# A change to a kernel

A Trainium2 kernel in raw Bass. Each change is traced through the code before it is run; then its result is given, and at the end why.

## The inputs

From the reference program:

~~~python
kernel_name = 'mk_adaln_d4_jaxref_r8_15a42c'
~~~

The reference program's inputs, by name, type and shape:

~~~text
L0_attn_x: float32 [16, 256, 256]
L0_attn_log_decay: float32 [16]
L0_attn_Wq: float32 [256, 256]
L0_attn_Wk: float32 [256, 256]
L0_attn_Wv: float32 [256, 256]
L0_attn_Wo: float32 [256, 256]
L0_attn_Wg1: float32 [256, 16]
L0_attn_Wg2: float32 [16, 256]
L0_attn_norm_w: float32 [256]
L0_ffn_lut: float32 [16]
L0_ffn_gate_idx: int32 [688, 256]
L0_ffn_up_idx: int32 [688, 256]
L0_ffn_down_idx: int32 [256, 688]
L0_c: float32 [16, 256]
L0_wmod: float32 [256, 1536]
L1_attn_Wq: float32 [256, 256]
L1_attn_Wk: float32 [256, 256]
L1_attn_Wv: float32 [256, 256]
L1_attn_Wo: float32 [256, 256]
L1_attn_lq1: float32 [8]
L1_attn_lk1: float32 [8]
L1_attn_lq2: float32 [8]
L1_attn_lk2: float32 [8]
L1_ffn_gate_w: float32 [8, 256]
L1_ffn_expert_w: float32 [8, 256, 256]
L1_ffn_expert_b: float32 [8, 256]
L1_c: float32 [16, 256]
L1_wmod: float32 [256, 1536]
L2_attn_B: float32 [128, 256]
L2_attn_C: float32 [256, 128]
L2_attn_D: float32 [256]
L2_ffn_weight: float32 [256, 256]
L2_ffn_lora_A: float32 [8, 16, 256]
L2_ffn_lora_B: float32 [8, 256, 16]
L2_ffn_router_w: float32 [8, 256]
L2_c: float32 [16, 256]
L2_wmod: float32 [256, 1536]
L3_attn_w_qkv: float32 [256, 768]
L3_attn_w_out: float32 [256, 256]
L3_attn_decay_param: float32 [16]
L3_ffn_select_weight: float32 [8, 256, 8]
L3_ffn_select_mean_diff: float32 [8, 256]
L3_ffn_imp_center: float32 [8]
L3_ffn_imp_slope: float32 [8]
L3_ffn_lora_update: float32 [8, 256, 8]
L3_ffn_lora_degen: float32 [8, 256, 8]
L3_ffn_bias_w: float32 [8, 256]
L3_ffn_debias_w: float32 [8, 256]
L3_c: float32 [16, 256]
L3_wmod: float32 [256, 1536]
~~~

## The kernel

This version passes the check below. Parts that the changes do not touch are left out, as marked.

~~~python
import math
from contextlib import ExitStack
import numpy as np
import concourse.bass as bass
from concourse import mybir
F32 = mybir.dt.float32
F32R = mybir.dt.float32r
BF16 = mybir.dt.bfloat16
I32 = mybir.dt.int32
ALU = mybir.AluOpType
ACT = mybir.ActivationFunctionType
AX = mybir.AxisListType
P = 128
B = 16
T = 256
TT = T // P
D = 256
KH = D // P
# ... lines 19 to 21 left out
HEADS = 16
HD = D // HEADS
# ... lines 24 to 30 left out
E = 8
NS = 64
# ... lines 33 to 52 left out
        self.sem, self.base, self.per = sem, base, per
# ... lines 54 to 60 left out
class Signals:
    def __init__(self, sig):
        self.stat_raw, self.stat, self.rstd_raw, self.rstd, self.xn = \
            sig("stat_raw"), sig("stat"), sig("rstd_raw"), sig("rstd"), sig("xn")
        self.xT, self.h, self.hfree, self.y, self.x = \
            sig("xT"), sig("h"), sig("hfree"), sig("y"), sig("x")
        self.acc, self.acc0, self.att, self.ax = \
            sig("acc"), sig("acc0"), sig("att"), sig("ax")
        self.bias_ps, self.clip, self.den_ps, self.e, self.ed = \
# ... lines 70 to 77 stand in the diff
        self.max_ps, self.mparts, self.ms, self.msplit, self.mx = \
            sig("max_ps"), sig("mparts"), sig("ms"), sig("msplit"), sig("mx")
        self.n_ps, self.num, self.o, self.oT, self.og = \
            sig("n_ps"), sig("num"), sig("o"), sig("oT"), sig("og")
        self.ogT, self.ogT_ps, self.oms, self.otok_ps, self.p_ps = \
            sig("ogT"), sig("ogT_ps"), sig("oms"), sig("otok_ps"), sig("p_ps")
        self.bits, self.leaf, self.tree = sig("bits"), sig("leaf"), sig("tree")
        self.parts, self.pick, self.picked, self.prob, self.pv = \
            sig("parts"), sig("pick"), sig("picked"), sig("prob"), sig("pv")
        self.q, self.q_ps, self.qs, self.rden = sig("q"), sig("q_ps"), sig("qs"), sig("rden")
        self.rl, self.rn, self.rn_raw, self.rt, self.scan = \
            sig("rl"), sig("rn"), sig("rn_raw"), sig("rt"), sig("scan")
        self.score, self.se_ps, self.split, self.sq, self.state = \
            sig("score"), sig("se_ps"), sig("split"), sig("sq"), sig("state")
        self.state_ps, self.sumk, self.tk, self.u, self.unit_ps = \
            sig("state_ps"), sig("sumk"), sig("tk"), sig("u"), sig("unit_ps")
        self.v, self.v_ps, self.wx, self.wx_ps, self.y1 = \
            sig("v"), sig("v_ps"), sig("wx"), sig("wx_ps"), sig("y1")
# ... lines 96 to 103 stand in the diff
    for i in range(first, lo):
        slot(Idx(None, i))
    with eng.Fori(lo // 2, hi // 2) as r:
        slot(Idx(r * 2, 0))
        slot(Idx(r * 2, 1))
    for i in range(hi, last + 1):
        slot(Idx(None, i))
def layout(**inputs):
# ... lines 112 to 114 left out
    two = lambda w: np.ascontiguousarray(w.reshape(KH, P, -1).transpose(1, 0, 2))
# ... lines 116 to 118 left out
    ident = np.eye(P, dtype=f)
# ... lines 120 to 147 left out
    out["ident_b"] = ident.astype(bf)
    out["later4"] = np.ascontiguousarray(np.broadcast_to(low.T[:, None], (P, 4, P))).astype(bf)
    out["earlier4"] = np.ascontiguousarray(np.broadcast_to(low[:, None], (P, 4, P))).astype(bf)
    out["no_max"] = np.zeros((3, 16, T), bf)
    out["l1_we"] = np.ascontiguousarray(a["L1_ffn_expert_w"].reshape(E, KH, P, D).transpose(2, 1, 0, 3))
    out["l1_gw"], out["l1_eb"] = two(a["L1_ffn_gate_w"].T), a["L1_ffn_expert_b"]
    out["l2_la"], out["l2_w"] = two(a["L2_ffn_lora_A"].reshape(P, D).T), two(a["L2_ffn_weight"].T)
    out["l2_rw"] = two(a["L2_ffn_router_w"].T)
# ... lines 156 to 172 stand in the diff
    ctx = ExitStack()
    with ctx:
        def sem(name):
            return ctx.enter_context(nc.semaphore(name))
        taken = {}
        def sb(name, shape, dt=F32, stack=ctx):
            taken[stack] = taken.get(stack, 0) + math.prod(shape[1:]) * (2 if dt == BF16 else 4)
            return stack.enter_context(nc.sbuf_tensor(name, shape, dt))
        common = ["stat_raw", "stat", "rstd_raw", "rstd", "xn", "xT", "h", "hfree", "y", "x"]
        per_phase = {
# ... lines 183 to 187 left out
            "L1_ffn": {"logit_ps": 1, "lcopy": 1, "rt": 16, "ed": 1, "e": 1, "g": 1, "gT_ps": 1, "gT": 1,
                       "bias_ps": 1, "acc0": 1, "unit_ps": 7, "acc": 16, "h_hi": 1, "h_lo": 1},
            "L2_ffn": {"logit_ps": 1, "lcopy": 1, "rt": 16, "ed": 1, "e": 1, "g": 1, "gT_ps": 1, "gT": 1,
                       "wx_ps": 1, "wx": 1, "ax": 1, "y_ps": 1},
            "L1_attn": {"q_ps": 1, "k_ps": 1, "q": 1, "k": 1, "v": 1, "split": 2, "parts": 1, "max_ps": 24, "max": 24,
                        "msplit": 6, "mparts": 2, "mT_ps": 2, "mT": 2, "score": 24, "prob": 24, "pv": 8, "oT": 8,
                        "otok_ps": 4, "rl": 4, "u": 4, "att": 1, "sq": 1, "ms": 1, "rn_raw": 1, "rn": 1, "og": 1,
                        "ogT_ps": 1, "ogT": 1, "y_ps": 1},
# ... lines 196 to 202 stand in the diff
        names = common + sorted({n for d in per_phase.values() for n in d})
        sems = {n: sem(n) for n in names}
        ga_in = [sem("ga_in0"), sem("ga_in1")]
        base = {n: 0 for n in names}
        sigs = []
        for p in range(first, last):
            per = {n: 1 for n in common} | per_phase.get(PHASES[p], {})
            sigs.append(Signals(lambda n: Sig(sems[n], base[n], per.get(n, 0))))
# ... lines 211 to 224 left out
        X = sb("X", [P, B, TT, D])
        ident = sb("ident", [P, P])
# ... lines 227 to 229 left out
        hT = [sb(f"hT{i}", [P, KH, T]) for i in range(2)]
# ... lines 231 to 250 left out
        PS = ctx.enter_context(nc.psum_tensor("PS", [P, 8, 512], F32))
        half_set = sem("half_set")
        setup = {n: sem("set_" + n) for n in ("exp", "wo", "decay", "pads", "dexp", "dsum", "ddec",
                                                    "we_hi", "we_lo", "lut_step", "f_ps", "f_step", "f_set", "a_zero", "a_wo", "a_dot", "a_exp", "a_lam",
                                                    "a_pad", "a_one")}
        wbuf = lambda n, shape, k=2, dt=F32: [sb(f"{n}{i}", shape, dt, work) for i in range(k)]
        work = ExitStack()
        we_lo = sb("we_lo", [P, KH, E, D], F32, work)
        work.close()
        work = ExitStack()
        l1_we = sb("l1_we", [P, KH, E, D], F32, work)
        l1_gw = sb("l1_gw", [P, KH, E], F32, work)
        l1_eb = sb("l1_eb", [E, D], F32, work)
        l1_acc = wbuf("l1_acc", [P, TT, D])
        work.close()
        work = ExitStack()
        l2_la, l2_w = sb("l2_la", [P, KH, P], F32, work), sb("l2_w", [P, KH, D], F32, work)
        l2_rw, l2_lb = sb("l2_rw", [P, KH, E], F32, work), sb("l2_lb", [P, D], F32, work)
        l2_sel = sb("l2_sel", [E, P], F32, work)
        l2_ax = wbuf("l2_ax", [P, T])
# ... lines 271 to 289 stand in the diff
        l2_dd_set = sem("l2_dd_set")
        ffn_size = max(taken[w] for w in taken if w is not ctx)
        beyond = ffn_size - 4 * (2 * KH * INTER + FT * D)
        work = ExitStack()
        wmod = [sb(f"wmod{i}", [P, KH, SECTIONS * D], F32, work) for i in range(LAYERS)]
        g_out = [sb(f"g_out{i}", [B, 2, D], F32, work) for i in range(LAYERS)]
        work.close()
        work = ExitStack()
# ... lines 298 to 304 left out
        work = ExitStack()
# ... lines 306 to 328 left out
        gate = wbuf("l0_gate", [P, TT, D])
        work.close()
        work = ExitStack()
# ... lines 332 to 354 left out
        before = taken[work] + 9 * 1024 - here
        work = ExitStack()
        sb("before", [P, before // 4], F32, work)
        act_sb, hid = wbuf("l0f_act", [P, T], 3), wbuf("l0f_hid", [P, T], 3)
# ... lines 359 to 362 left out
        work = ExitStack()
# ... lines 364 to 367 left out
        work = ExitStack()
# ... lines 369 to 375 left out
        l3_sk, l3_kv, l3_skv, l3_qs = (sb("l3_" + n, [P, KH, T], F32, work) for n in ("sk", "kv", "skv", "qs"))
# ... lines 377 to 405 left out
        def ln_rstd(pool, pl, s, b):
# ... lines 407 to 409 left out
            pool.tensor_tensor(rs[b.par][:, :], mv[b.par][:, :, 1], eps[:, 0:TT], ALU.add).then_inc(s.rstd_raw.sem, 1)
# ... lines 411 to 429 left out
        def modulate(act, pl, s, b):
            sub = first + pl
            act.wait_ge(*s.xT(b))
            if has(pl, b - 2):
                act.wait_ge(*s.hfree(b - 2))
            for kh in range(KH):
                last_ = act.activation(hT[b.par][:, kh, :], PS[:, 0, kh * T:(kh + 1) * T], ACT.Identity,
                                       bias=modT[:, sub, 0, kh, bass.ds(b.n, 1)],
# ... lines 438 to 450 left out
        def add_to_x(pool, pl, s, b):
            pool.wait_ge(*s.y(b))
            pool.tensor_tensor(xb(b), xb(b), y_sb[b.par][:, :, :], ALU.add).then_inc(s.x.sem, 1)
# ... lines 454 to 469 left out
        def ahead(step, eng, pl, i, k):
            b = i + k
            if b.reg is not None or b.off < B:
                if b.ok and (b.reg is not None or b.off >= begun.get((step, pl), 0)):
                    step(eng, pl, sigs[pl], b)
            elif i.off < B and pl + 1 < len(sigs) and b.off - B < depth(step, pl + 1):
                step(eng, pl + 1, sigs[pl + 1], Idx(None, b.off - B))
                begun[step, pl + 1] = b.off - B + 1
# ... lines 478 to 482 left out
        def mod_tensor(pe):
            pe.wait_ge(const_in, 16 * n_const)
            pe.wait_ge(M["silu"], 1)
            for i in range(LAYERS):
# ... lines 487 to 494 left out
                for sub in range(2):
                    for c in range(2):
                        for m in range(KH):
                            at = ((sub * 2 + c) * KH + m) * B
# ... lines 499 to 511 left out
        def mod_vector(dve):
            for i in range(LAYERS):
# ... lines 514 to 526 left out
                dve.scalar_tensor_tensor(g_out[i][:, :, :], twice, -1.0, size, ALU.add, ALU.mult).then_inc(M["ga"], 1)
# ... lines 528 to 531 left out
                dve.tensor_scalar(to[:, :, 1, :], cols[:, :, 1, :], 1.0, None, ALU.add).then_inc(M["col"], 1)
                if i == 0:
                    early(ln_stats, dve)
                    early(ln_apply, dve)
                    if first == 0:
                        dve.wait_ge(setup["exp"], 1)
                        dve.tensor_tensor(l0_decay[:, :, :], l0_decay[:, :, :],
                                          causal[:, :].unsqueeze(1).broadcast_to([P, HEADS, T]), ALU.mult).then_inc(setup["decay"], 1)
# ... lines 540 to 545 left out
        def bank(i, rows=P):
            return PS[0:rows, i, :]
        JOBS = [(m, r, first_) for m in range(KH) for first_ in (True, False) for r in range(4)]
        N_JOBS = len(JOBS)
        def l0a_tensor(pe, pl, s):
# ... lines 551 to 559 left out
            def project_q(b):
                pe.wait_ge(*s.h(b))
                if (b - 1).ok:
                    pe.wait_ge(*s.gate(b - 1))
# ... lines 564 to 580 left out
            def project_g1(b):
# ... lines 582 to 584 left out
                last_.then_inc(s.hfree.sem, 1)
            def project_gate(b):
# ... lines 587 to 591 left out
                last_.then_inc(s.gate_ps.sem, 1)
# ... lines 593 to 643 left out
            def out(b):
# ... lines 645 to 649 left out
                last_.then_inc(s.y_ps.sem, 1)
# ... lines 651 to 686 left out
        def l0a_scalar(act, pl, s):
# ... lines 688 to 698 left out
            def slot(i):
# ... lines 700 to 710 left out
                if i.ok:
# ... lines 712 to 718 left out
                    act.wait_ge(*s.hfree(i))
                    if d.ok:
                        act.wait_ge(*s.gate_ps(d))
                    act.activation(g1T[i.par][:, :], PS[0:HD, 2, 0:T], ACT.Copy).then_inc(s.kg.sem, 1)
                ahead(modulate, act, pl, i, 1)
                if d.ok:
                    act.wait_ge(*s.ogT_ps(d))
                    if (d - 1).ok:
                        act.wait_ge(*s.y_ps(d - 1))
# ... lines 728 to 930 left out
        def l0f_vector(dve, pl, s):
# ... lines 932 to 938 left out
            def slot(i):
# ... lines 940 to 942 left out
                if i.ok:
                    for m in range(FT):
# ... lines 945 to 950 left out
                        dve.tensor_tensor(hid[m % 3][0:r, :], act_sb[m % 3][0:r, :], PS[0:r, 1 + m % 3, T:2 * T],
                                          ALU.mult).then_inc(s.hid.sem, 1)
                        if m == 0 and (i - 2).ok:
                            dve.wait_ge(*s.y_ps(i - 2))
                        if m == 0:
                            ahead(ln_apply, dve, pl, i, 1)
                        dve.wait_ge(*s.hid(i, m + 1))
                        split_hi(dve, hid_parts[i.par][0:r, 0, m, :], hid[m % 3][0:r, :]).then_inc(s.hid_hi.sem, 1)
                        if m == 4 and (i + 1).ok:
                            high_bits(i + 1)
                if (i - 1).ok:
                    dve.wait_ge(*s.y_ps(i - 1))
                    gated(dve, pl, s, i - 1, bank(4).rearrange("p (t d) -> p t d", t=TT))
            slots(dve, slot, -2, (4, 14), B)
        def l0f_pool(pool, pl, s):
# ... lines 966 to 970 left out
            def slot(i):
                ahead(ln_rstd, pool, pl, i, 2)
                if i.ok:
                    for m in range(FT):
                        r = rows_of(m)
                        pool.wait_ge(*s.hid_hi(i, m + 1))
                        pool.tensor_tensor(hid_parts[i.par][0:r, 1, m, :].bitcast(F32R), hid[m % 3][0:r, :], hid_parts[i.par][0:r, 0, m, :],
                                           ALU.subtract).then_inc(s.hid_lo.sem, 1)
# ... lines 979 to 987 left out
        def l3a_tensor(pe, pl, s):
# ... lines 989 to 999 left out
            def denominators(b):
# ... lines 1001 to 1003 left out
                for t in range(TT):
                    for m in range(KH):
                        at = t * HEADS + m * (P // HD)
# ... lines 1007 to 1018 left out
            def out(b):
# ... lines 1020 to 1026 left out
                last_.then_inc(s.y_ps.sem, 1)
# ... lines 1028 to 1042 left out
        def l3a_scalar(act, pl, s):
# ... lines 1044 to 1046 left out
            def elu_parts(i, n, ps, done):
                act.wait_ge(*ps(i))
# ... lines 1049 to 1059 left out
            def slot(i):
                if i.ok:
                    elu_parts(i, 0, s.q_ps, s.eq)
                    elu_parts(i, 1, s.k_ps, s.ek)
                    act.wait_ge(*s.hfree(i))
# ... lines 1065 to 1071 left out
        def l3a_vector(dve, pl, s):
            memory_free(dve, pl)
            def features(i, n, done, ready):
# ... lines 1075 to 1078 left out
                dve.scalar_tensor_tensor(l3_qk[n][:, :, :].rearrange("p k t -> p (k t)"), l3_e[n][:, :], 1.0, l3_r[n][:, :],
                                         ALU.min, ALU.add).then_inc(done.sem, 1)
            def over_den(b):
# ... lines 1082 to 1087 left out
                dve.reciprocal(den, den).then_inc(s.rden.sem, 1)
            def slot(i):
# ... lines 1090 to 1101 left out
                if (i - 2).ok:
                    dve.wait_ge(*s.y_ps(i - 2))
# ... lines 1104 to 1118 left out
            dve.tensor_scalar(l3_dec[:, :], l3_dec[:, :], 1.0, None, ALU.add).then_inc(setup["dsum"], 1)
            dve.wait_ge(setup["dsum"], 1)
            dve.reciprocal(l3_dec[:, :], l3_dec[:, :]).then_inc(setup["ddec"], 1)
            dve.wait_ge(setup["ddec"], 1)
            slots(dve, slot, -2, (6, 14), B + 1)
        def l3a_pool(pool, pl, s):
            memory_free(pool, pl)
            def slot(i):
                ahead(ln_rstd, pool, pl, i, 2)
                if i.ok:
# ... lines 1129 to 1140 left out
                    if (b - 2).ok:
                        pool.wait_ge(*s.y_ps(b - 2))
# ... lines 1143 to 1164 left out
        def route(dve, pl, s, b):
            n = [0]
            def link(ins):
                n[0] += 1
                ins.then_inc(s.rt.sem, 1)
# ... lines 1170 to 1178 left out
            dve.tensor_tensor(rt_d[:, :], rt_m[:, 1, :], rt_m[:, 0, :], ALU.subtract).then_inc(s.ed.sem, 1)
# ... lines 1180 to 1185 left out
            dve.tensor_tensor(rt_g[b.par][:, :, :], rt_o[:, 0], rt_o[:, 1], ALU.add).then_inc(s.g.sem, 1)
        def route_exp(act, pl, s, b):
            act.wait_ge(*s.ed(b))
            if PHASES[first + pl] == "L3_ffn":
                act.activation(l3_ee[:, :, :], l3_ez[:, :, :], ACT.Exp).then_inc(s.e.sem, 1)
            else:
                act.activation(rt_e[:, :], rt_d[:, :], ACT.Exp).then_inc(s.e.sem, 1)
        def gates_T(pe, pl, s, b, bk):
            pe.wait_ge(*s.g(b))
            if (b - 1).ok:
                pe.wait_ge(*s.gT(b - 1))
            for t in range(TT):
                last_ = pe.transpose(PS[0:E, bk, t * P:(t + 1) * P], rt_g[b.par][:, t, :], ident[:, :])
            last_.then_inc(s.gT_ps.sem, 1)
        def gates_T_copy(act, pl, s, b, bk):
            act.wait_ge(*s.gT_ps(b))
            act.activation(rt_gT[:, :], PS[0:E, bk, 0:T], ACT.Copy).then_inc(s.gT.sem, 1)
        def l1f_tensor(pe, pl, s):
# ... lines 1204 to 1206 left out
            def slot(i):
                b = i
                if b.ok:
                    for u in range(8):
# ... lines 1211 to 1220 left out
                        last_.then_inc((s.hfree if u == 7 else s.unit_ps).sem, 1)
# ... lines 1222 to 1254 left out
        def l1f_vector(dve, pl, s):
# ... lines 1256 to 1261 left out
            dve.tensor_tensor(we_lo[:, :, :, :].bitcast(F32R), l1_we[:, :, :, :], we_hi[:, :, :, :], ALU.subtract).then_inc(setup["we_lo"], 1)
            def high_bits(b):
                dve.wait_ge(*s.h(b))
                if (b - 2).ok:
                    dve.wait_ge(*s.hfree(b - 2))
                split_hi(dve, h_parts[b.par][:, 0], hT[b.par][:, :, :]).then_inc(s.h_hi.sem, 1)
            def slot(i):
# ... lines 1269 to 1271 left out
                if b.ok:
                    n = 0
                    for q in range(4):
                        for e in range(2):
                            for t in range(TT):
                                if n == 0:
                                    dve.wait_ge(*s.acc0(b))
                                if e == 0:
                                    u = 2 * q + t
                                    if u == 7:
                                        dve.wait_ge(*s.hfree(b))
# ... lines 1283 to 1287 left out
                                dve.scalar_tensor_tensor(l1_acc[b.par][:, t, :], bank(1 + (2 * q + t) % 4)[:, e * D:(e + 1) * D],
                                                         rt_g[b.par][:, t, x_:x_ + 1], l1_acc[b.par][:, t, :],
                                                         ALU.mult, ALU.add).then_inc(s.acc.sem, 1)
# ... lines 1291 to 1318 left out
        def l2f_tensor(pe, pl, s):
            psum_free(pe, pl)
            pe.wait_ge(w_in[5], 16 * len(weights[5]))
            def slot(i):
# ... lines 1323 to 1341 left out
                if b.ok:
# ... lines 1343 to 1346 left out
                    last_.then_inc(s.y_ps.sem, 1)
                if i.ok:
                    for kh in range(KH):
                        last_ = pe.matmul(bank(1)[:, 0:T], l2_la[:, kh, :], h[:, kh, :], start=kh == 0, stop=kh == 1)
                    last_.then_inc(s.hfree.sem, 1)
# ... lines 1352 to 1367 left out
        def l2f_vector(dve, pl, s):
            memory_free(dve, pl)
            def slot(i):
# ... lines 1371 to 1374 left out
                if b.ok:
                    dve.wait_ge(*s.wx(b))
                    dve.wait_ge(*s.hfree(b))
                    if (b - 2).ok:
                        dve.wait_ge(*s.y_ps(b - 2))
                    dve.tensor_tensor(l2_ax[b.par][:, :], bank(1)[:, 0:T], l2_wx[:, :], ALU.mult).then_inc(s.ax.sem, 1)
                ahead(ln_stats, dve, pl, i, 2)
                if b.ok:
                    dve.wait_ge(*s.y_ps(b))
                    gated(dve, pl, s, b, PS[:, 3 + 2 * b.par:5 + 2 * b.par, 0:D])
            slots(dve, slot, -2, (4, 14), B)
# ... lines 1386 to 1397 stand in the diff
                    pe.wait_ge(*s.h(i))
# ... lines 1399 to 1435 stand in the diff
                    for t in range(TT):
# ... lines 1437 to 1518 stand in the diff
                    if (b - 1).ok:
                        dve.wait_ge(*s.y_ps(b - 1))
                    dve.tensor_tensor(l3_zz[:, :], PS[0:NS + E, 7, 0:T], l3_mx[b.par][:, :], ALU.mult).then_inc(s.zz.sem, 1)
                if (i - 1).ok:
                    b = i - 1
                    n = [0]
                    def link(ins):
                        n[0] += 1
                        ins.then_inc(s.tk.sem, 1)
# ... lines 1528 to 1532 left out
                    dve.tensor_scalar(l3_oms[b.par][:, :], rt_m[:, 0, :], -1.0, 1.0, ALU.mult, ALU.add).then_inc(s.oms.sem, 1)
                    dve.tensor_tensor(rt_g[b.par][:, :, :], rt_o[:, 0], rt_m[:, 0, :].unsqueeze(2).broadcast_to([P, TT, E]),
                                      ALU.mult).then_inc(s.g.sem, 1)
                if (i - 2).ok:
                    b = i - 2
                    dve.wait_ge(*s.y_ps(b))
                    if (b - 1).ok:
                        dve.wait_ge(*s.y(b - 1))
                    for t in range(TT):
                        dve.scalar_tensor_tensor(l3_y1[:, t, :], l3_ht[b.par][:, t, :], l3_oms[b.par][:, t:t + 1],
                                                 bank(4)[:, t * D:(t + 1) * D], ALU.mult, ALU.add).then_inc(s.y1.sem, 1)
# ... lines 1544 to 1562 left out
        def l1a_tensor(pe, pl, s):
# ... lines 1564 to 1579 left out
            def project_v(b, t):
# ... lines 1581 to 1585 left out
                if t == TT - 1:
                    last_.then_inc(s.hfree.sem, 1)
# ... lines 1588 to 1653 left out
            def values(b, gg):
# ... lines 1655 to 1659 left out
                at = gg % 2 * T
# ... lines 1661 to 1687 left out
            def out(b):
# ... lines 1689 to 1693 left out
                last_.then_inc(s.y_ps.sem, 1)
# ... lines 1695 to 1733 left out
        def l1a_scalar(act, pl, s):
# ... lines 1735 to 1737 left out
            def copy_maxT(b, half_):
# ... lines 1739 to 1741 left out
                act.activation(maxT[half_][:, :], PS[0:48, 1, :].bitcast(BF16)[:, 0:T], ACT.Copy).then_inc(s.mT.sem, 1)
# ... lines 1743 to 1757 left out
            def slot(i):
                if (i + 1).ok:
                    for n, ps, done, scale in ((1, s.k_ps, s.k, 1.0), (0, s.q_ps, s.q, QK_SCALE)):
                        act.wait_ge(*ps(i + 1))
# ... lines 1762 to 1776 left out
                if (i + 1).ok:
                    act.wait_ge(*s.hfree(i + 1))
# ... lines 1779 to 1793 left out
        def l1a_vector(dve, pl, s):
# ... lines 1795 to 1800 left out
            dve.tensor_reduce(lam[:, 0:2], lam_p[:, :, :], AX.X, ALU.add).then_inc(setup["a_dot"], 1)
# ... lines 1802 to 1805 left out
            def maxima(b, gg):
                for n in range(3):
# ... lines 1808 to 1813 left out
                    dve.tensor_reduce(to, src, AX.X, ALU.max, negate=True).then_inc(s.max.sem, 1)
            def by_token(b):
                for n in range(4):
# ... lines 1817 to 1820 left out
                    dve.reciprocal(rl_, o[:, :, HD]).then_inc(s.rl.sem, 1)
                    dve.wait_ge(*s.rl(b, n + 1))
                    dve.tensor_tensor(l1_t[:, qt, 16 * gh:16 * gh + 16, :], o[:, :, 0:HD],
                                      rl_.unsqueeze(2).broadcast_to([P, 16, HD]), ALU.mult).then_inc(s.u.sem, 1)
            def subtract(b):
# ... lines 1826 to 1829 left out
            def slot(i):
                ahead(ln_stats, dve, pl, i, 3)
                for k in range(8):
# ... lines 1833 to 1838 left out
                    if (i - 1).ok:
# ... lines 1840 to 1842 left out
                        if k == 5:
                            dve.wait_ge(*s.sq(b))
                            dve.tensor_reduce(l1_ms[:, :], l1_sq[:, :, :], AX.X, ALU.add).then_inc(s.ms.sem, 1)
# ... lines 1846 to 1850 left out
                if (i - 1).ok:
                    dve.wait_ge(*s.y_ps(i - 1))
# ... lines 1853 to 1870 left out
        def l1a_pool(pool, pl, s):
# ... lines 1872 to 1875 left out
            def split_qk(b):
                pool.wait_ge(*s.q(b))
                pool.wait_ge(*s.k(b))
                pool.tensor_tensor(qk_rest[:, :, :], qk32[:, :, :], qk_parts[b.par][:, 0, :, :], ALU.subtract).then_inc(s.split.sem, 1)
                pool.wait_ge(*s.split(b, 1))
                pool.tensor_tensor(qk_parts[b.par][:, 1, :, :], qk_rest[:, :, :], zero[:, :].unsqueeze(1).broadcast_to([P, 2, KH * T]), ALU.add).then_inc(s.split.sem, 1)
# ... lines 1882 to 1884 left out
            def split_max(b, half_):
# ... lines 1886 to 1894 left out
                pool.tensor_tensor(part(0), m, nil, ALU.add).then_inc(s.msplit.sem, 1)
                pool.wait_ge(*s.msplit(b, 3 * half_ + 1))
                pool.tensor_tensor(rest, m, part(0), ALU.subtract).then_inc(s.msplit.sem, 1)
                pool.wait_ge(*s.msplit(b, 3 * half_ + 2))
                pool.tensor_tensor(part(1), rest, nil, ALU.add).then_inc(s.msplit.sem, 1)
                pool.wait_ge(*s.msplit(b, 3 * half_ + 3))
                pool.tensor_tensor(part(2), rest, part(1), ALU.subtract).then_inc(s.mparts.sem, 1)
            def slot(i):
# ... lines 1903 to 1907 left out
                if (i - 1).ok:
                    b = i - 1
                    pool.wait_ge(*s.att(b))
                    pool.tensor_tensor(l1_sq[:, :, :], l1_att[:, :, :], l1_att[:, :, :], ALU.mult).then_inc(s.sq.sem, 1)
                    pool.wait_ge(*s.ms(b))
                    pool.tensor_tensor(l1_ms[:, :], l1_ms[:, :], eps_sum1[:, 0:TT * HEADS], ALU.add).then_inc(s.rn_raw.sem, 1)
# ... lines 1914 to 1927 left out
        def l1a_stack_sync(sp, pl, s, i):
# ... lines 1929 to 1934 left out
            for pr in range(2):
# ... lines 1936 to 1942 left out
                sp.dma_start(QS[i.par][r0:r0 + 3, :, pr, :], ins["no_max"]).then_inc(stack_in[i.par], 16)
# ... lines 1944 to 1954 left out
        def l2a_tensor(pe, pl, s):
# ... lines 1956 to 1958 left out
            def slot(i):
# ... lines 1960 to 1968 left out
                if b.ok:
# ... lines 1970 to 1978 left out
                    last_.then_inc(s.hfree.sem, 1)
            slots(pe, slot, -1, (2, 14), B - 1)
        def l2a_scalar(act, pl, s):
            memory_free(act, pl)
            def slot(i):
                if i.ok:
                    act.wait_ge(*s.state_ps(i))
                    if has(0, i - 2):
                        act.wait_ge(*s.hfree(i - 2))
                    act.activation(l2_st[i.par][:, :], PS[:, 1, 0:T], ACT.Tanh).then_inc(s.state.sem, 1)
                ahead(modulate, act, pl, i, 1)
            slots(act, slot, -1, (2, 14), B - 1)
        def l2a_vector(dve, pl, s):
# ... lines 1992 to 1996 left out
            def slot(i):
                ahead(ln_stats, dve, pl, i, 2)
                ahead(ln_apply, dve, pl, i, 1)
                if i.ok:
                    dve.wait_ge(*s.hfree(i))
# ... lines 2002 to 2016 left out
        rows = lambda x: x.partition_broadcast(P)
        tables = [(l0_ld[:, :], rows(ins["l0_ld"])), (l0_age[:, :], ins["l0_age"]), (causal[:, :], ins["causal"])]
        weights = {0: [(l0_w[n][:, :, :], ins["l0_w" + n]) for n in "qkvo"] + [
            (l0_wg1[:, :, :], ins["l0_wg1"]), (l0_wg2[:, :], ins["l0_wg2"]), (rank[:, :, :], ins["rank"]),
            (l0_nw[:, :], ins["l0_nw"]), (l0_side[:, :], ins["l0_side"]), (l0_lut[:, :], rows(ins["l0_lut"]))],
            1: [],
            2: [(l1_w[n][:, :, :], ins["l1_w" + n]) for n in "qkvo"] + [
                (lam_v[:, :, :, :], rows(ins["lam_v"])), (ident_b[:, :], ins["ident_b"]), (later4[:, :, :], ins["later4"]),
                (earlier4[:, :, :], ins["earlier4"])],
# ... lines 2026 to 2035 stand in the diff
        @block.sync
        def _(sp):
            for to, src in consts:
                sp.dma_start(to, src).then_inc(const_in, 16)
            for i in range(LAYERS):
                sp.dma_start(wmod[i][:, :, :], ins["wmod"][i].rearrange("(k p) n -> p k n", p=P)).then_inc(wmod_in[i], 16)
                if i == 0 and first == 0:
                    for to, src in tables:
                        sp.dma_start(to, src).then_inc(table_in, 16)
                if i == 1:
                    sp.dma_start(X[:, 0:4], ins["x"][0:4].rearrange("b t p d -> p b t d")).then_inc(x_in[0], 16)
# ... lines 2047 to 2053 left out
            if first == 0:
                sp.wait_ge(M["col_ps"], LAYERS)
                sp.dma_start(l0_idx[:, :, :], ins["l0_idx"].rearrange("p (b n) -> p b n", b=B)).then_inc(idx_in, 16)
            sp.dma_start(X[:, 4:B], ins["x"][4:B].rearrange("b t p d -> p b t d")).then_inc(x_in[1], 16)
# ... lines 2058 to 2111 left out
def declare_and_build(nc, arrays, first=0, last=8):
    ins = {k[3:]: nc.dram_tensor(k, v.shape, mybir.dt.from_np(v.dtype), kind="ExternalInput").ap() for k, v in arrays.items()}
# ... lines 2114 to 2123 left out
~~~

## The check

Each version is built for the chip and then run in the instruction-level simulator with its race detector on. The run must end, and the outputs must be finite and agree with the reference within bounds. A version can fail by a data race, a semaphore race, a deadlock, NaN or inf, wrong values, a read of memory that it has not written, or a refusal by the build. The simulator fills memory that was never written with NaN and refuses most reads of bytes that still belong to an earlier tile.

## Change 1, to the kernel above

~~~diff
--- before.py
+++ after.py
@@ -70,8 +70,8 @@
             sig("bias_ps"), sig("clip"), sig("den_ps"), sig("e"), sig("ed")
         self.ek, self.eq, self.g, self.gT, self.gT_ps = \
             sig("ek"), sig("eq"), sig("g"), sig("gT"), sig("gT_ps")
-        self.gate, self.gate_ps, self.hid, self.hsq, self.ht = \
-            sig("gate"), sig("gate_ps"), sig("hid"), sig("hsq"), sig("ht")
+        self.gate, self.gate_ps, self.hid, self.hs, self.ht = \
+            sig("gate"), sig("gate_ps"), sig("hid"), sig("hs"), sig("ht")
         self.htok_ps, self.k, self.k_ps, self.kg = sig("htok_ps"), sig("k"), sig("k_ps"), sig("kg")
         self.lcopy, self.logit_ps, self.mT, self.mT_ps, self.max = \
             sig("lcopy"), sig("logit_ps"), sig("mT"), sig("mT_ps"), sig("max")
@@ -96,8 +96,7 @@
         self.kv = sig("kv")
         self.wide, self.wide_ps = sig("wide"), sig("wide_ps")
         self.h_hi, self.h_lo, self.hid_hi, self.hid_lo = sig("h_hi"), sig("h_lo"), sig("hid_hi"), sig("hid_lo")
-        self.y_ps, self.z, self.zT_ps, self.zr, self.zz = \
-            sig("y_ps"), sig("z"), sig("zT_ps"), sig("zr"), sig("zz")
+        self.y_ps, self.zr, self.zz = sig("y_ps"), sig("zr"), sig("zz")
 def slots(eng, slot, first, steady, last):
     lo, hi = steady
     assert lo % 2 == 0 and hi % 2 == 0 and hi > lo
@@ -156,17 +155,13 @@
     out["l2_lb"] = np.ascontiguousarray(a["L2_ffn_lora_B"].transpose(0, 2, 1)).reshape(P, D)
     out["l2_sel"] = (np.arange(E)[:, None] == k[None, :] // (P // E)).astype(f)
     rows = lambda w: w.transpose(1, 0, 2).reshape(D, NS)
-    out["l3_sw"] = two(rows(a["L3_ffn_select_weight"]))
-    out["l3_up"] = two(np.concatenate([rows(a["L3_ffn_lora_update"]), np.zeros((D, E), f)], 1))
-    out["l3_md"], out["l3_db"], out["l3_mdr"] = two(a["L3_ffn_select_mean_diff"].T), two(a["L3_ffn_debias_w"].T), a["L3_ffn_select_mean_diff"]
-    out["l3_cs"] = np.stack([a["L3_ffn_imp_center"], a["L3_ffn_imp_slope"]], 1)
+    out["l3_us"] = two(np.concatenate([rows(a["L3_ffn_lora_update"]), rows(a["L3_ffn_select_weight"])], 1))
+    out["l3_md"], out["l3_db"] = two(a["L3_ffn_select_mean_diff"].T), two(a["L3_ffn_debias_w"].T)
+    out["l3_cs"] = np.stack([a["L3_ffn_imp_center"], a["L3_ffn_imp_slope"]])
     out["l3_dg"] = np.concatenate([a["L3_ffn_lora_degen"].transpose(0, 2, 1).reshape(NS, D), a["L3_ffn_bias_w"]])
     blk = (np.arange(NS)[:, None] // (NS // E) == np.arange(E)[None, :]).astype(f)
-    out["l3_blk"] = np.concatenate([blk, np.zeros((P - NS, E), f)])
-    out["l3_own"] = np.concatenate([blk, np.zeros((E, E), f)])
+    out["l3_blk"] = np.concatenate([blk, blk])
     out["l3_e72"] = np.ascontiguousarray(np.concatenate([blk, np.eye(E, dtype=f)]).T)
-    out["l3_tail"] = (np.arange(NS + E) >= NS).astype(f)[:, None]
-    out["l3_one"] = np.ones((P, E), f)
     out["rank"] = np.broadcast_to(np.arange(E, 0, -1).astype(f), (P, TT, E)).copy()
     return {"in_" + k: v for k, v in out.items()}
 def build(nc, ins, y_out, first=0, last=8):
@@ -196,7 +191,7 @@
             "L3_attn": {"q_ps": 1, "k_ps": 1, "q": 1, "k": 1, "eq": 1, "ek": 1, "v": 1, "kv": 1, "scan": 1, "sumk": 1,
                         "num": 1, "qs": 1, "den_ps": 1, "clip": 1, "rden": 1, "wide": 1, "wide_ps": 1, "o": 1,
                         "y_ps": 1},
-            "L3_ffn": {"p_ps": 1, "htok_ps": 1, "hsq": 1, "sq": 1, "mx": 1, "ht": 1, "n_ps": 1, "zr": 3, "z": 1, "zT_ps": 1,
+            "L3_ffn": {"p_ps": 1, "htok_ps": 1, "hs": 2, "sq": 1, "mx": 1, "ht": 1, "n_ps": 1, "zr": 6,
                        "tk": 7, "ed": 1, "e": 1, "g": 1, "oms": 1, "gT_ps": 1, "gT": 1, "se_ps": 1, "zz": 1, "y_ps": 1, "y1": 2},
             "L2_attn": {"state_ps": 1, "state": 1},
         }
@@ -271,19 +266,17 @@
         l2_wx = sb("l2_wx", [P, T], F32, work)
         work.close()
         work = ExitStack()
-        l3_sw, l3_up = sb("l3_sw", [P, KH, NS], F32, work), sb("l3_up", [P, KH, NS + E], F32, work)
-        l3_md, l3_db, l3_m2 = (sb("l3_" + n, [P, KH, E], F32, work) for n in ("md", "db", "m2"))
-        l3_mdr, l3_mdsq = sb("l3_mdr", [E, D], F32, work), sb("l3_mdsq", [E, D], F32, work)
-        l3_cs, l3_md2 = sb("l3_cs", [E, 2], F32, work), sb("l3_md2", [E, 1], F32, work)
+        l3_us = sb("l3_us", [P, KH, P], F32, work)
+        l3_md, l3_db, l3_m2, l3_mdsq = (sb("l3_" + n, [P, KH, E], F32, work) for n in ("md", "db", "m2", "mdsq"))
+        l3_cs, l3_md2 = sb("l3_cs", [P, 2, E], F32, work), sb("l3_md2", [P, E], F32, work)
         l3_dg = sb("l3_dg", [NS + E, D], F32, work)
         l3_e72 = sb("l3_e72", [E, NS + E], F32, work)
-        l3_blk, l3_own = sb("l3_blk", [P, E], F32, work), sb("l3_own", [NS + E, E], F32, work)
-        l3_tail, l3_one = sb("l3_tail", [NS + E, 1], F32, work), sb("l3_one", [P, E], F32, work)
-        l3_g1, l3_g0 = sb("l3_g1", [NS, E], F32, work), sb("l3_g0", [NS + E, E], F32, work)
-        l3_c1, l3_c0 = sb("l3_c1", [NS, 1], F32, work), sb("l3_c0", [NS + E, 1], F32, work)
-        l3_hsq, l3_sq = sb("l3_hsq", [P, KH, T], F32, work), sb("l3_sq", [P, T], F32, work)
+        l3_blk, l3_ones = sb("l3_blk", [P, E], F32, work), sb("l3_ones", [P, P], F32, work)
+        l3_g01, l3_c01 = sb("l3_g01", [P, E], F32, work), sb("l3_c01", [P, 1], F32, work)
+        l3_sq = sb("l3_sq", [P, T], F32, work)
+        l3_h2, l3_hs = wbuf("l3_h2", [P, TT, D]), wbuf("l3_hs", [P, TT])
         l3_mx, l3_ht, l3_oms = wbuf("l3_mx", [NS + E, T]), wbuf("l3_ht", [P, TT, D]), wbuf("l3_oms", [P, TT])
-        l3_n, l3_z, l3_zz = sb("l3_n", [E, T], F32, work), sb("l3_z", [E, T], F32, work), sb("l3_zz", [NS + E, T], F32, work)
+        l3_n, l3_zz = sb("l3_n", [P, TT, E], F32, work), sb("l3_zz", [NS + E, T], F32, work)
         l3_ez, l3_ee, l3_y1 = sb("l3_ez", [P, TT, E], F32, work), sb("l3_ee", [P, TT, E], F32, work), sb("l3_y1", [P, TT, D], F32, work)
         work.close()
         lut_lo = sb("lut_lo", [P, 2 * KH * INTER + FT * D])
@@ -1386,12 +1379,25 @@
         def l3f_tensor(pe, pl, s):
             psum_free(pe, pl)
             pe.wait_ge(w_in[7], 16 * len(weights[7]))
+            pe.wait_ge(setup["f_step"], 1)
             for kh in range(KH):
-                pe.matmul(PS[0:NS, 7, 0:E], l3_sw[:, kh, :], l3_md[:, kh, :], start=kh == 0, stop=kh == 1)
-            for kh in range(KH):
-                last_ = pe.matmul(PS[0:NS + E, 7, 8:8 + E], l3_up[:, kh, :], l3_db[:, kh, :], start=kh == 0, stop=kh == 1)
+                pe.matmul(PS[:, 6, 0:E], l3_ones[:, :], l3_mdsq[:, kh, :], start=kh == 0, stop=kh == 1)
+            for c, w in ((0, l3_db), (E, l3_md)):
+                for kh in range(KH):
+                    last_ = pe.matmul(PS[:, 7, c:c + E], l3_us[:, kh, :], w[:, kh, :], start=kh == 0, stop=kh == 1)
             last_.then_inc(setup["f_ps"], 1)
             pe.wait_ge(setup["f_set"], 1)
+            def distances(b):
+                pe.wait_ge(*s.sq(b))
+                if (b - 1).ok:
+                    pe.wait_ge(*s.zr(b - 1, 4))
+                for t in range(TT):
+                    pe.matmul(bank(3)[:, t * E:(t + 1) * E], l3_sq[NS:P, t * P:(t + 1) * P], l3_blk[NS:P, :], start=True, stop=True)
+                for t in range(TT):
+                    for kh in range(KH):
+                        last_ = pe.matmul(bank(3)[:, (TT + t) * E:(TT + t + 1) * E], hT[b.par][:, kh, t * P:(t + 1) * P],
+                                          l3_m2[:, kh, :], start=kh == 0, stop=kh == 1)
+                last_.then_inc(s.hfree.sem, 1)
             def slot(i):
                 h = hT[i.par]
                 if i.ok:
@@ -1399,37 +1405,25 @@
                     if (i - 1).ok:
                         pe.wait_ge(*s.mx(i - 1))
                     for kh in range(KH):
-                        pe.matmul(PS[0:NS, 1, 0:T], l3_sw[:, kh, :], h[:, kh, :], start=kh == 0, stop=kh == 1)
-                    for kh in range(KH):
-                        last_ = pe.matmul(PS[0:NS + E, 1, T:2 * T], l3_up[:, kh, :], h[:, kh, :], start=kh == 0, stop=kh == 1)
+                        last_ = pe.matmul(PS[:, 1, 0:T], l3_us[:, kh, :], h[:, kh, :], start=kh == 0, stop=kh == 1)
                     last_.then_inc(s.p_ps.sem, 1)
-                if (i - 2).ok:
-                    gates_T(pe, pl, s, i - 2, 6)
-                if i.ok:
                     if (i - 1).ok:
                         pe.wait_ge(*s.ht(i - 1))
                     for t in range(TT):
                         for kh in range(KH):
                             last_ = pe.transpose(bank(2)[:, t * D + kh * P:t * D + (kh + 1) * P], h[:, kh, t * P:(t + 1) * P], ident[:, :])
                     last_.then_inc(s.htok_ps.sem, 1)
+                if (i - 2).ok:
+                    gates_T(pe, pl, s, i - 2, 6)
                 ahead(ln_transpose, pe, pl, i, 1)
+                if i.ok:
+                    distances(i)
                 if (i - 2).ok:
                     b = i - 2
                     pe.wait_ge(*s.gT(b))
                     if (b - 1).ok:
                         pe.wait_ge(*s.zz(b - 1))
                     pe.matmul(PS[0:NS + E, 7, 0:T], l3_e72[:, :], rt_gT[:, :], start=True, stop=True).then_inc(s.se_ps.sem, 1)
-                if (i - 1).ok:
-                    b = i - 1
-                    pe.wait_ge(*s.z(b))
-                    if (b - 1).ok:
-                        pe.wait_ge(*s.ed(b - 1))
-                    for t in range(TT):
-                        last_ = pe.matmul(bank(5)[:, t * E:(t + 1) * E], l3_z[:, t * P:(t + 1) * P], ident[0:E, 0:E],
-                                          start=True, stop=True)
-                    last_.then_inc(s.zT_ps.sem, 1)
-                if (i - 2).ok:
-                    b = i - 2
                     pe.wait_ge(*s.zz(b))
                     if (b - 1).ok:
                         pe.wait_ge(*s.y1(b - 1))
@@ -1437,82 +1431,77 @@
                         last_ = pe.matmul(bank(4)[:, t * D:(t + 1) * D], l3_zz[:, t * P:(t + 1) * P], l3_dg[:, :],
                                           start=True, stop=True)
                     last_.then_inc(s.y_ps.sem, 1)
-                if i.ok:
-                    pe.wait_ge(*s.sq(i))
-                    if (i - 1).ok:
-                        pe.wait_ge(*s.z(i - 1))
-                    pe.matmul(PS[0:E, 3, 0:T], l3_blk[:, :], l3_sq[:, :], start=True, stop=True)
-                    for kh in range(KH):
-                        pe.matmul(PS[0:E, 3, T:2 * T], l3_one[:, :], l3_hsq[:, kh, :], start=kh == 0, stop=False)
-                    for kh in range(KH):
-                        last_ = pe.matmul(PS[0:E, 3, T:2 * T], l3_m2[:, kh, :], h[:, kh, :], start=False, stop=kh == 1)
-                    last_.then_inc(s.hfree.sem, 1)
             slots(pe, slot, -1, (4, 14), B + 1)
         def l3f_scalar(act, pl, s):
             memory_free(act, pl)
             act.wait_ge(setup["f_set"], 1)
             def slot(i):
                 if i.ok:
-                    act.wait_ge(*s.h(i))
+                    act.wait_ge(*s.p_ps(i))
                     if (i - 1).ok:
                         act.wait_ge(*s.hfree(i - 1))
-                    act.activation(l3_hsq[:, :, :], hT[i.par][:, :, :], ACT.Square)
-                    act.wait_ge(*s.p_ps(i))
-                    act.activation(l3_sq[0:NS, :], PS[0:NS, 1, 0:T], ACT.Square, bias=l3_c1[:, 0:1]).then_inc(s.sq.sem, 1)
+                    act.activation(l3_sq[NS:P, :], PS[NS:P, 1, 0:T], ACT.Square, bias=l3_c01[NS:P, 0:1]).then_inc(s.sq.sem, 1)
+                    act.wait_ge(*s.htok_ps(i))
+                    if (i - 2).ok:
+                        act.wait_ge(*s.zr(i - 2, 2))
+                    for t in range(TT):
+                        act.activation(l3_h2[i.par][:, t, :], bank(2)[:, t * D:(t + 1) * D], ACT.Square,
+                                       accum_out=l3_hs[i.par][:, t:t + 1]).then_inc(s.hs.sem, 1)
                 if (i - 2).ok:
                     gates_T_copy(act, pl, s, i - 2, 6)
-                if (i - 1).ok:
-                    route_exp(act, pl, s, i - 1)
                 if i.ok:
                     if (i - 2).ok:
                         act.wait_ge(*s.zz(i - 2))
-                    act.activation(l3_mx[i.par][:, :], PS[0:NS + E, 1, T:2 * T], ACT.Identity, bias=l3_c0[:, 0:1])\
+                    act.activation(l3_mx[i.par][0:NS, :], PS[0:NS, 1, 0:T], ACT.Identity, bias=l3_c01[0:NS, 0:1])\
                        .then_inc(s.mx.sem, 1)
-                ahead(modulate, act, pl, i, 1)
-                if i.ok:
-                    act.wait_ge(*s.htok_ps(i))
                     if (i - 2).ok:
                         act.wait_ge(*s.y1(i - 2))
                     act.activation(l3_ht[i.par][:, :, :].rearrange("p t d -> p (t d)"), bank(2), ACT.Copy).then_inc(s.ht.sem, 1)
+                if (i - 1).ok:
+                    route_exp(act, pl, s, i - 1)
+                ahead(modulate, act, pl, i, 1)
             slots(act, slot, -1, (4, 14), B + 1)
         def l3f_vector(dve, pl, s):
             memory_free(dve, pl)
             dve.wait_ge(w_in[7], 16 * len(weights[7]))
+            f = setup["f_step"]
+            dve.memset(l3_ones[:, :], 1.0)
+            for i in range(2):
+                dve.memset(l3_mx[i][NS:NS + E, :], 1.0)
+            dve.tensor_tensor(l3_mdsq[:, :, :], l3_md[:, :, :], l3_md[:, :, :], ALU.mult)
+            dve.tensor_scalar(l3_m2[:, :, :], l3_md[:, :, :], -2.0, None, ALU.mult).then_inc(f, 1)
             dve.wait_ge(setup["f_ps"], 1)
-            f = setup["f_step"]
-            dve.memset(l3_sq[NS:P, :], 0.0)
-            dve.tensor_tensor(l3_g1[:, :], PS[0:NS, 7, 0:E], l3_blk[0:NS, :], ALU.mult)
-            dve.tensor_tensor(l3_g0[:, :], PS[0:NS + E, 7, 8:8 + E], l3_own[:, :], ALU.mult)
-            dve.tensor_tensor(l3_mdsq[:, :], l3_mdr[:, :], l3_mdr[:, :], ALU.mult)
-            dve.tensor_scalar(l3_m2[:, :, :], l3_md[:, :, :], -2.0, None, ALU.mult).then_inc(f, 1)
-            dve.wait_ge(f, 1)
-            dve.tensor_reduce(l3_c1[:, :], l3_g1[:, :], AX.X, ALU.add, negate=True)
-            dve.tensor_reduce(l3_c0[:, :], l3_g0[:, :], AX.X, ALU.add, negate=True)
-            dve.tensor_reduce(l3_md2[:, :], l3_mdsq[:, :], AX.X, ALU.add).then_inc(f, 1)
+            dve.tensor_copy(l3_md2[:, :], PS[:, 6, 0:E])
+            for r, c in ((slice(0, NS), 0), (slice(NS, P), E)):
+                last_ = dve.tensor_tensor(l3_g01[r, :], PS[r, 7, c:c + E], l3_blk[r, :], ALU.mult)
+            last_.then_inc(f, 1)
             dve.wait_ge(f, 2)
-            dve.tensor_tensor(l3_c0[:, :], l3_c0[:, :], l3_tail[:, :], ALU.add).then_inc(setup["f_set"], 1)
+            dve.tensor_reduce(l3_c01[:, :], l3_g01[:, :], AX.X, ALU.add, negate=True).then_inc(setup["f_set"], 1)
             dve.wait_ge(setup["f_set"], 1)
+            every = lambda row: row.unsqueeze(1).broadcast_to([P, TT, E])
             def slot(i):
                 ahead(ln_apply, dve, pl, i, 1)
                 if (i - 1).ok:
                     b = i - 1
+                    ps = lambda at: bank(3)[:, at * TT * E:(at + 1) * TT * E].rearrange("p (t e) -> p t e", t=TT)
                     dve.wait_ge(*s.hfree(b))
-                    dve.tensor_scalar(l3_n[:, :], PS[0:E, 3, T:2 * T], l3_md2[:, 0:1], None, ALU.add).then_inc(s.zr.sem, 1)
+                    dve.tensor_tensor(l3_n[:, :, :], ps(1), every(l3_md2[:, :]), ALU.add).then_inc(s.zr.sem, 1)
                     dve.wait_ge(*s.zr(b, 1))
-                    dve.reciprocal(l3_n[:, :], l3_n[:, :]).then_inc(s.zr.sem, 1)
+                    dve.wait_ge(*s.hs(b, 2))
+                    dve.tensor_tensor(l3_n[:, :, :], l3_n[:, :, :], l3_hs[b.par][:, :].unsqueeze(2).broadcast_to([P, TT, E]),
+                                      ALU.add).then_inc(s.zr.sem, 1)
                     dve.wait_ge(*s.zr(b, 2))
-                    dve.tensor_tensor(l3_n[:, :], l3_n[:, :], PS[0:E, 3, 0:T], ALU.mult).then_inc(s.zr.sem, 1)
+                    dve.reciprocal(l3_n[:, :, :], l3_n[:, :, :]).then_inc(s.zr.sem, 1)
                     dve.wait_ge(*s.zr(b, 3))
-                    if (b - 1).ok:
-                        dve.wait_ge(*s.zT_ps(b - 1))
-                    dve.tensor_scalar(l3_z[:, :], l3_n[:, :], l3_cs[:, 0:1], l3_cs[:, 1:2], ALU.subtract, ALU.mult).then_inc(s.z.sem, 1)
-                if (i - 1).ok:
-                    b = i - 1
-                    dve.wait_ge(*s.zT_ps(b))
+                    dve.tensor_tensor(l3_n[:, :, :], l3_n[:, :, :], ps(0), ALU.mult).then_inc(s.zr.sem, 1)
+                    dve.wait_ge(*s.zr(b, 4))
+                    dve.tensor_tensor(l3_n[:, :, :], l3_n[:, :, :], every(l3_cs[:, 0, :]), ALU.subtract).then_inc(s.zr.sem, 1)
+                    dve.wait_ge(*s.zr(b, 5))
+                    dve.tensor_tensor(l3_n[:, :, :], l3_n[:, :, :], every(l3_cs[:, 1, :]), ALU.mult).then_inc(s.zr.sem, 1)
+                    dve.wait_ge(*s.zr(b, 6))
                     if (b - 1).ok:
                         dve.wait_ge(*s.e(b - 1))
-                    dve.tensor_scalar(l3_ez[:, :, :].rearrange("p t e -> p (t e)"), bank(5)[:, 0:TT * E], -1.0, 88.0,
-                                      ALU.mult, ALU.min).then_inc(s.ed.sem, 1)
+                    dve.tensor_scalar(l3_ez[:, :, :], l3_n[:, :, :], -1.0, 88.0, ALU.mult, ALU.min).then_inc(s.ed.sem, 1)
                 if (i - 2).ok:
                     b = i - 2
                     dve.wait_ge(*s.se_ps(b))
@@ -2026,10 +2015,9 @@
             3: [(l1_we[:, :, :, :], ins["l1_we"]), (l1_gw[:, :, :], ins["l1_gw"]), (l1_eb[:, :], ins["l1_eb"])],
             5: [(l2_la[:, :, :], ins["l2_la"]), (l2_w[:, :, :], ins["l2_w"]), (l2_rw[:, :, :], ins["l2_rw"]),
                 (l2_lb[:, :], ins["l2_lb"]), (l2_sel[:, :], ins["l2_sel"])],
-            7: [(l3_sw[:, :, :], ins["l3_sw"]), (l3_up[:, :, :], ins["l3_up"]), (l3_md[:, :, :], ins["l3_md"]),
-                (l3_db[:, :, :], ins["l3_db"]), (l3_mdr[:, :], ins["l3_mdr"]), (l3_cs[:, :], ins["l3_cs"]), (l3_dg[:, :], ins["l3_dg"]),
-                (l3_blk[:, :], ins["l3_blk"]), (l3_own[:, :], ins["l3_own"]), (l3_e72[:, :], ins["l3_e72"]),
-                (l3_tail[:, :], ins["l3_tail"]), (l3_one[:, :], ins["l3_one"])],
+            7: [(l3_us[:, :, :], ins["l3_us"]), (l3_md[:, :, :], ins["l3_md"]), (l3_db[:, :, :], ins["l3_db"]),
+                (l3_cs[:, :, :], rows(ins["l3_cs"])), (l3_dg[:, :], ins["l3_dg"]), (l3_blk[:, :], ins["l3_blk"]),
+                (l3_e72[:, :], ins["l3_e72"])],
             6: [(l3_wqkv[:, :, :], ins["l3_wqkv"]), (l3_wo[:, :, :], ins["l3_wo"]), (l3_head[:, :], ins["l3_head"]),
                 (l3_dec[:, :], ins["l3_dec"])],
             4: [(l2_b[:, :, :], ins["l2_b"]), (l2_c[:, :], ins["l2_c"]), (l2_d[:, :], ins["l2_d"])]}
~~~

### Trace

1. Hunks in order.
- `Signals`: `hsq` becomes `hs`; `z` and `zT_ps` go; `zr` and `zz` stay.
- `layout`: `l3_sw` and `l3_up` merge into `l3_us` (update columns 0-63, select columns 64-127); `l3_cs` becomes [2, E]; `l3_blk` is blk stacked twice; `l3_mdr`, `l3_own`, `l3_tail` and `l3_one` go.
- `per_phase`: `hs` 2, `zr` 6.
- Buffers: `l3_us`, `l3_ones`, `l3_g01`, `l3_c01`, `l3_h2`, `l3_hs` are new; `l3_n` is now [P, TT, E].
- `l3f_tensor`: setup products go to banks 6 and 7; `distances` in bank 3 comes before the `se_ps` matmul; the bank 5 transpose goes.
- `l3f_scalar`: Square reads bank 1 rows 64-127; Square with `accum_out` reads bank 2; `ht` moves up and `route_exp` moves down, behind it.
- `l3f_vector`: new setup and a six-step `zr` chain.
- Weights list 7: matches the new buffers.

2. Setup order. Is everything that PE reads written first? `l3_ones` and `l3_mdsq` come from DVE ahead of `l3_m2 ... .then_inc(f, 1)`, and PE has `pe.wait_ge(setup["f_step"], 1)`. DVE is a strict FIFO, and the increment sits on the last of those instructions. PE then writes bank 6 and bank 7, and `f_ps` is on the last matmul; matmuls complete in program order by the Trainium skill's TensorE page. DVE waits `f_ps`, reads both banks, raises f to 2, waits 2, reduces into `l3_c01`, and raises `f_set`. PE and ACT wait `f_set`. The order is closed.

3. Bank 7 setup groups. Columns 0-7 and 8-15 each run start=True then an accumulating matmul directly after. The second group's start clears bits for the bank, but the first group is finished by then, so its data stays. Bank 3 in `distances` has the same shape: four column ranges, each group finished before the next starts. Sound.

4. Values. Rows 0-63 of `l3_c01` are minus update·debias, rows 64-127 minus select·mean_diff, both masked by `l3_blk`. `l3_mx` rows 64-71 are set to 1.0 once, and ACT writes only `[0:NS]` afterwards. Before, the tail column put 1 there on a zero product. These agree. `l3_n` is |m|² − 2h·m, plus the sum of h² from `l3_hs`, inverted, times the squared projections, minus center, times slope. The formula is the old one, laid out by token.

5. Operand legality. The distance matmul has K=64 at partitions 64-127 for both `l3_sq[NS:P]` and `l3_blk[NS:P]`, so the starts match. `l3_sq[NS:P]` is written from PSUM rows 64-127. The add of `ps(1)` takes one PSUM input. Nothing to refuse here.

6. Bank 3 reuse. `distances(b)` waits `zr(b - 1, 4)`; DVE's reads of bank 3 are at steps 1 and 4, so the bank is read out before it is overwritten. `l3_hs` is read at step 2, and ACT waits `zr(i - 2, 2)` before rewriting that parity. Ordered.

7. Now the moved ACT block. ACT's program in slot i reads, in order: Square for `sq`; `hs`; `gates_T_copy(i-2)`; wait `zz(i - 2)`; `mx`; wait `y1(i - 2)`; `ht`; then `route_exp(act, pl, s, i - 1)`, which waits `ed(i-1)` and raises `e(i-1)`; then `modulate`. Before the change `route_exp` stood ahead of both the `zz` and `y1` waits. Question: can DVE deliver `y1(i-2)` without `e(i-1)`?

8. DVE's slot i, in order: `ln_apply(i+1)`; the `zr` chain and `ed(i-1)`; wait `se_ps(i-2)` and `zz(i-2)`; the block `if (i - 1).ok: b = i - 1` with its `tk` links, `l3_oms` and `g(i-1)`; only then `if (i - 2).ok`, wait `y_ps(i-2)`, and the two `scalar_tensor_tensor` that raise `y1(i-2)`. The `tk` block's first lines (1528 to 1532) are left out. Its visible end reads `rt_m[:, 0, :]` to form `l3_oms` of block i-1, and the only product of `ed(i-1)` is `l3_ee`, written by `route_exp(i-1)`. `ed(i-1)` itself is raised in this same slot, so `e(i-1)` cannot be waited for earlier than that. The gate values of i-1 need `l3_ee` of i-1, so the wait on `e(i-1)` must lie between `ed(i-1)` and `oms`, ahead of `y1(i-2)` on the queue.

9. First trips. Slot 0: ACT has no i-2 and no i-1; it passes. DVE does no b work. Slot 1: ACT does `sq(1)`, `hs(1)`, `mx(1)`, `ht(1)` with no wait on `zz` or `y1`, since (i-2) is -1; then `route_exp(0)` waits `ed(0)`, which DVE raises after `hfree(0)` and `hs(0, 2)`. DVE gets `e(0)` and makes `g(0)`. Slot 1 closes.

10. Slot 2. PE does `p_ps(2)`, `htok_ps(2)` (after `ht(1)`), `gates_T(0)`, `distances(2)` after `sq(2)` and `zr(1, 4)`, then `se_ps(0)` after `gT(0)`, then `y_ps(0)` after `zz(0)`. ACT does `sq(2)`, `hs(2)` after `zr(0, 2)`, `gT(0)`, then waits `zz(0)`. DVE makes `zr(1)`, `ed(1)`, `zz(0)`. ACT writes `mx(2)` and stops at `act.wait_ge(*s.y1(i - 2))`, that is `y1(0)`, count base+2. DVE enters the `tk` block of b=1 and needs `e(1)`. ACT raises `e(1)` only in `route_exp(1)`, behind the `y1(0)` wait. DVE raises `y1(0)` only behind the `tk` block. Both queues are in order, and each waits on the other.

11. Could another source break the circle? `e` is raised only in `route_exp`, and `y1` for this phase only in the DVE loop at the end of the slot. Counts of earlier phases enter through `base`, so they give no slack. PE runs on to `y_ps(0)` and helps neither. The circle stands on every schedule.

12. Other waits for completeness. The `zz(i-2)` wait alone is harmless: DVE raises it before the `tk` block. The dropped `z` and `zT_ps` waits leave with bank 5 and `l3_z`.

13. Weighing. Setup, values, bank reuse and operands close. The circle between ACT at `y1(0)` and DVE at `e(1)` is met at the third slot of `L3_ffn`, whatever the timing. Its one unseen link is the exact place of the `e(i-1)` wait, and the data flow leaves no other place for it. The forecast is a run that stops with the engines waiting on each other.

Verdict before the run: it deadlocks (chance of passing: 4 in 100).

### Result

The version deadlocked.

~~~text
DeadlockException: Deadlock detected!
simulate(): machine quiescent with 19 timeline(s) still parked — deadlock:
  core 0 I-18320: parked on SemWait { wait: SyncWait { sync_type: semaphore, id: 106, ant_name: Some("h"), wait_mode: sem_ge_imm, wait_value: Some(116), wait_reg: None }, receive_overhead_ns: 12 }
  core 0 I-2358: parked on SemWait { wait: SyncWait { sync_type: semaphore, id: 101, ant_name: Some("stat"), wait_mode: sem_ge_imm, wait_value: Some(117), wait_reg: None }, receive_overhead_ns: 8 }
  core 0 I-5027: parked on SemWait { wait: SyncWait { sync_type: semaphore, id: 191, ant_name: Some("y1"), wait_mode: sem_ge_imm, wait_value: Some(2), wait_reg: None }, receive_overhead_ns: 8 }
  core 0 I-795: parked on SemWait { wait: SyncWait { sync_type: semaphore, id: 108, ant_name: Some("y"), wait_mode: sem_ge_imm, wait_value: Some(113), wait_reg: None }, receive_overhead_ns: 0 }
  core 0 I-9850: parked on SemWait { wait: SyncWait { sync_type: semaphore, id: 118, ant_name: Some("e"), wait_mode: sem_ge_imm, wait_value: Some(34), wait_reg: None }, receive_overhead_ns: 7 }
[cut]
~~~

## Trying a fix

Steps 7 to 11 found this circle. The message matches: ACT is parked on `y1` at 2, which is `y1(0)`, and DVE on `e` at 34, which is `e(1)` after 32 earlier counts. `route_exp` must stand ahead of the `y1` wait; its former place supplies that.

~~~diff
--- before.py
+++ after.py
@@ -1450,4 +1450,6 @@
                 if (i - 2).ok:
                     gates_T_copy(act, pl, s, i - 2, 6)
+                if (i - 1).ok:
+                    route_exp(act, pl, s, i - 1)
                 if i.ok:
                     if (i - 2).ok:
@@ -1458,6 +1460,4 @@
                         act.wait_ge(*s.y1(i - 2))
                     act.activation(l3_ht[i.par][:, :, :].rearrange("p t d -> p (t d)"), bank(2), ACT.Copy).then_inc(s.ht.sem, 1)
-                if (i - 1).ok:
-                    route_exp(act, pl, s, i - 1)
                 ahead(modulate, act, pl, i, 1)
             slots(act, slot, -1, (4, 14), B + 1)
~~~

`ed(i - 1)` needs `hfree(i - 1)` and `hs(i - 1, 2)`, both from earlier slots, so ACT can raise `e(i - 1)` before it waits for `y1(i - 2)`. DVE then finishes the routing block and raises `y1(i - 2)`. No count and no buffer changes. The remaining risk is a second fault behind the deadlock: values, or a race in the new bank 3 and `l3_hs` code. The waits traced there close, so a pass is likely. Chance of passing: 87 in 100.

The patched version passed the check.

The run confirms that the deadlock is gone and the check passes; the patched version was not run on a chip. The patch cures the fault. It gives up this part of the change: `mx(i)` and `ht(i)` again stand behind the wait for `ed(i - 1)`, while `ht` stays ahead of `modulate`. Between `mx` and the `y1` wait is another place, since the `zz` wait is harmless by step 12; that version was not run.

## Why change 1 failed

The deciding rule is from the Trainium skill's PSUM page: ScalarE and VectorE queues are strict FIFO, so a blocked wait holds all that follows. Before the change, `e` of block i-1 was raised ahead of any wait on block i-2 that DVE satisfies after its routing. A chip would hang too, since no outside instruction raises either semaphore.

The trace in hindsight. The forecast was right. Steps 7, 8 and 10 decided it: the order on ACT, the order on DVE, and the closed circle. Step 8 rested on left-out lines for the place of the `e` wait. The message gives semaphores and counts and names no engine; the printed lines supply the engines. Together they settle it: while `y1(0)` is incomplete, DVE cannot have left slot 2, and an instruction is parked there on `e(1)`.

Step 13 says "third slot of `L3_ffn`". ACT's `slots` starts at -1, so slot 2 is its fourth call. Step 8 calls `l3_ee` "the only product of `ed(i-1)`"; the instruction that raises `ed` writes `l3_ez`, and `route_exp` turns it into `l3_ee`. Step 8 also lists `zz(i-2)` under a DVE wait; DVE raises `zz` there and does not wait on it, as steps 10 and 12 say.

No second fault showed in the patched run.

To carry over. When a change moves an instruction that raises a semaphore behind a wait on the same in-order queue, trace the engine that satisfies that wait and check whether it must first receive the semaphore just moved, across blocks in flight such as i-1 and i-2.
